# Single-row carry between blocks in the attention pass, a deeper gather ring in the collecting pass, and grouped semaphore release in the projection pass

A Trainium2 kernel in raw Bass, reviewed for correctness before it was run.

## The reference

~~~python
import numpy as np
import jax
import jax.numpy as jnp
def _softmax(x, axis=-1):
    return jax.nn.softmax(x, axis=axis)
def _gelu(x):
    return jax.nn.gelu(x, approximate=True)
def _silu(x):
    return jax.nn.silu(x)
def _sigmoid(x):
    return jax.nn.sigmoid(x)
def _layernorm(x, axis=-1, eps=1e-05):
    m = jnp.mean(x, axis=axis, keepdims=True)
    v = jnp.var(x, axis=axis, keepdims=True)
    return (x - m) / jnp.sqrt(v + eps)
def _scatter_add(tgt, idx, src, axis=0):
    return tgt.at[idx].add(src)
def _segment_sum(src, seg, n):
    return jax.ops.segment_sum(src, seg, n)
kernel_name = 'mk_gnn_preln_d2_gnn_r8_1e4cef'
def setup_inputs(seed: int=0):
    np.random.seed(seed)
    _w = jnp.asarray
    def _rec_inputs():
        import jax
        import jax.numpy as jnp
        _gk = jax.random.key(seed)
        x = -8.776e-05 + 1 * jax.random.normal(jax.random.fold_in(_gk, 1), (12500, 256), jnp.float32)
        _s = jax.random.randint(jax.random.fold_in(_gk, 2), (100000,), 0, 12500, jnp.int32)
        _d = jax.random.randint(jax.random.fold_in(_gk, 3), (100000,), 0, 12500, jnp.int32)
        _loop = jnp.arange(12500, dtype=jnp.int32)
        src = jnp.concatenate([_s, _d, _loop])
        dst = jnp.concatenate([_d, _s, _loop])
        _o = jnp.argsort(dst, stable=True)
        src = src[_o]
        dst = dst[_o]
        edge_type_16 = jax.random.randint(jax.random.fold_in(_gk, 12), (212500,), 0, 16, jnp.int32)
        edge_weight1 = jax.random.uniform(jax.random.fold_in(_gk, 13), (212500, 1), jnp.float32, 0.0, 1)
        return (x, src, dst, edge_type_16, edge_weight1)
    x, src, dst, edge_type_16, edge_weight1 = _rec_inputs()
    def _L0_gnn_setup():
        import jax, jax.numpy as jnp
        import numpy as np
        N = 2500
        E = 40000
        HID = 256
        HEADS = 8
        HD = HID // HEADS
        key = jax.random.key(seed)
        ks = jax.random.split(key, 12)
        scale = 1.0 / np.sqrt(HID).astype(np.float32)
        def lin_w(k):
            return jax.random.normal(k, (HID, HID), jnp.float32) * scale
        def lin_b(k):
            return jax.random.normal(k, (HID,), jnp.float32) * 0.01
        return {'h': jax.random.normal(ks[0], (N, HID), jnp.float32), 'Wq': lin_w(ks[1]), 'bq': lin_b(ks[2]), 'Wk': lin_w(ks[3]), 'bk': lin_b(ks[4]), 'Wv': lin_w(ks[5]), 'bv': lin_b(ks[6]), 'Wo': lin_w(ks[7]), 'bo': lin_b(ks[8]), 'rows': jax.random.randint(ks[9], (E,), 0, N), 'cols': jax.random.randint(ks[10], (E,), 0, N)}
    _L0_gnn_all = _L0_gnn_setup()
    _L0_gnn_in = {k: v for k, v in _L0_gnn_all.items() if k in ('Wq', 'bq', 'Wk', 'bk', 'Wv', 'bv', 'Wo', 'bo')}
    del _L0_gnn_all
    def _L1_gnn_setup():
        import jax, jax.numpy as jnp
        import numpy as np
        N_NODES = 6250
        N_EDGES = 100000
        NUM_RELS = 16
        FEAT = 256
        OUT = 256
        key = jax.random.key(seed)
        ks = jax.random.split(key, 7)
        h = jax.random.normal(ks[0], (N_NODES, FEAT), dtype=jnp.float32)
        norm = jax.random.uniform(ks[1], (N_EDGES, 1), dtype=jnp.float32)
        weight = jax.random.normal(ks[2], (NUM_RELS, FEAT, OUT), dtype=jnp.float32) * 0.05
        gate_weight = jax.random.normal(ks[3], (NUM_RELS, FEAT, 1), dtype=jnp.float32) * 0.05
        src = jax.random.randint(ks[4], (N_EDGES,), 0, N_NODES)
        dst = jax.random.randint(ks[5], (N_EDGES,), 0, N_NODES)
        rel_type = jax.random.randint(ks[6], (N_EDGES,), 0, NUM_RELS)
        return {'h': h, 'norm': norm, 'weight': weight, 'gate_weight': gate_weight, 'src': src, 'dst': dst, 'rel_type': rel_type}
    _L1_gnn_all = _L1_gnn_setup()
    _L1_gnn_in = {k: v for k, v in _L1_gnn_all.items() if k in ('weight', 'gate_weight')}
    del _L1_gnn_all
    return {'x': x, 'src': src, 'dst': dst, 'edge_type_16': edge_type_16, 'edge_weight1': edge_weight1, 'L0_gnn_Wq': _L0_gnn_in['Wq'], 'L0_gnn_bq': _L0_gnn_in['bq'], 'L0_gnn_Wk': _L0_gnn_in['Wk'], 'L0_gnn_bk': _L0_gnn_in['bk'], 'L0_gnn_Wv': _L0_gnn_in['Wv'], 'L0_gnn_bv': _L0_gnn_in['bv'], 'L0_gnn_Wo': _L0_gnn_in['Wo'], 'L0_gnn_bo': _L0_gnn_in['bo'], 'L1_gnn_weight': _L1_gnn_in['weight'], 'L1_gnn_gate_weight': _L1_gnn_in['gate_weight']}
def reference(x, src, dst, edge_type_16, edge_weight1, L0_gnn_Wq, L0_gnn_bq, L0_gnn_Wk, L0_gnn_bk, L0_gnn_Wv, L0_gnn_bv, L0_gnn_Wo, L0_gnn_bo, L1_gnn_weight, L1_gnn_gate_weight):
    import jax
    import jax.numpy as jnp
    def _L0_gnn_ref(h, Wq, bq, Wk, bk, Wv, bv, Wo, bo, rows, cols):
        import jax, jax.numpy as jnp
        import numpy as np
        N = 2500
        E = 40000
        HID = 256
        HEADS = 8
        HD = HID // HEADS
        n = h.shape[0]
        scaling = HD ** (-0.5)
        q = (h @ Wq + bq).reshape(n, HD, HEADS) * scaling
        k = (h @ Wk + bk).reshape(n, HD, HEADS)
        v = (h @ Wv + bv).reshape(n, HD, HEADS)
        s = jnp.einsum('edh,edh->eh', q[rows], k[cols])
        m = jax.ops.segment_max(s, rows, num_segments=n)
        e = jnp.exp(s - m[rows])
        z = jax.ops.segment_sum(e, rows, num_segments=n)
        attn = e / z[rows]
        out = jax.ops.segment_sum(attn[:, None, :] * v[cols], rows, num_segments=n)
        return out.reshape(n, -1) @ Wo + bo
    def _L1_gnn_ref(h, norm, weight, gate_weight, src, dst, rel_type):
        import jax, jax.numpy as jnp
        import numpy as np
        N_NODES = 6250
        N_EDGES = 100000
        NUM_RELS = 16
        FEAT = 256
        OUT = 256
        n_nodes = h.shape[0]
        all_msg = jnp.einsum('nf,rfo->rno', h, weight)
        msg = all_msg[rel_type, src] * norm
        all_gate = jnp.einsum('nf,rf->rn', h, gate_weight[..., 0])
        gate = jax.nn.sigmoid(all_gate[rel_type, src])[:, None]
        msg = msg * gate
        agg = jax.ops.segment_sum(msg, dst, num_segments=n_nodes)
        return jax.nn.relu(agg)
    h = jnp.maximum(_layernorm(x, axis=-1), 0.0)
    x = x + _L0_gnn_ref(h, L0_gnn_Wq, L0_gnn_bq, L0_gnn_Wk, L0_gnn_bk, L0_gnn_Wv, L0_gnn_bv, L0_gnn_Wo, L0_gnn_bo, src, dst)
    h = jnp.maximum(_layernorm(x, axis=-1), 0.0)
    x = x + _L1_gnn_ref(h, edge_weight1, L1_gnn_weight, L1_gnn_gate_weight, src, dst, edge_type_16)
    return x
_drawn_inputs = setup_inputs
def setup_inputs(seed=0):
    import zlib
    import numpy as np
    out = dict(_drawn_inputs(seed))
    spreads = {}
    factors = {'L0_gnn_bq': 64.0, 'L0_gnn_bk': 64.0, 'L0_gnn_bv': 5.826, 'L0_gnn_bo': 6.444}
    for name, (base, spread) in spreads.items():
        noise = np.random.default_rng([zlib.crc32(name.encode()), seed]).standard_normal(out[name].shape)
        drawn = base * np.exp(spread * noise) if base else spread * noise
        out[name] = jnp.asarray(drawn.astype(out[name].dtype))
    for name, factor in factors.items():
        out[name] = (out[name] * factor).astype(out[name].dtype)
    return out
~~~

## The kernel before

This version passed the check below.

Parts that the change does not touch are left out, as marked.

~~~python
import concourse.bass as bass
from concourse import mybir
from contextlib import ExitStack
F32 = mybir.dt.float32
F32R = mybir.dt.float32r
BF16 = mybir.dt.bfloat16
I32 = mybir.dt.int32
ALU = mybir.AluOpType
ACT = mybir.ActivationFunctionType
AX = mybir.AxisListType
P = 128
D = 256
C = D // P
H = 8
HD = D // H
R = 16
N = 12500
E = 212500
B = 14
PAIRS = B // 2
RING = 3
BLOCKS = -(-E // (P * B))
FULL = E // (P * B)
TAIL = E - FULL * P * B
LAST = BLOCKS - 1
LAST_B = -(-TAIL // P)
LAST_P = TAIL // LAST_B
assert LAST_P * LAST_B == TAIL
TILES = -(-N // P)
COLUMNS = BLOCKS * B
PAD_NODE = 16384
ROW = 2 * D + H
AGG = D + H
EPS = 1e-5
NEG = -3e38
TINY = 1e-30
QG = [4, 4, 4, 2]
assert LAST_B == 9
GROUP_STEPS = 11
WEIGH_STEPS = 13
ANY_SEMS = ("any_ready", "any_filled", "any_kv_in", "any_q_in", "any_max_in", "any_acc_in", "any_max_out",
            "any_written", "any_grouped", "any_weighed", "any_put", "any_exps_got", "any_msg_in", "any_total_in",
            "any_total_out", "any_grouped_c", "any_added", "any_q_taken", "any_q_out")
LIST_SEMS = ("src_in", "weight_in", "rows_in", "scratch_out", "scratch_in", "prev_in", "list_stores")
# ... lines 45 to 53 left out
def step(j, u, by=0):
    k = u + by
    return RING * (j + k // RING) + k % RING, k % RING, j + k // RING
def columns_of(i):
    return LAST_B if i == LAST else B
def groups_of(i):
# ... lines 60 to 65 left out
def build(nc, x, src, dst, etype, eweight, wq, bq, wk, bk, wv, bv, wo, bo, wrel, wgate, out):
    def dram(name, shape, dt):
        return nc.dram_tensor(name, shape, dt, kind="Internal").ap()
# ... lines 69 to 80 left out
    with ExitStack() as whole:
        def keep(name, shape, dt):
            return whole.enter_context(nc.sbuf_tensor(name, shape, dt))
        any_sems = {name: whole.enter_context(nc.semaphore(name)) for name in ANY_SEMS}
        list_sems = {name: whole.enter_context(nc.semaphore(name)) for name in LIST_SEMS}
# ... lines 86 to 108 left out
        late_in = whole.enter_context(nc.semaphore("late_in"))
# ... lines 110 to 115 left out
        messages(nc, x, agg_rows, w_o, b_o, wrel, gate_w, x1_rows, msg_rows, ident, eps)
        collect(nc, msg_rows, x1_rows, iota_row, msg_idx, weight, local, base, low_base, low_shift, out)
        collect_any(nc, any_sems, msg_rows, x1_rows, acc_rows, irregular, ident, iota_row, iota_col, msg_idx, weight, local,
                    base, out)
def project(nc, sems, x, src, dst, etype, eweight, wq, bq, wk, bk, wv, bv, hT_rows, kv_rows, run_flags, local_rows, end_rows,
            fault_rows, ident, iota_row, iota_col, eps, src_idx, msg_idx, weight, local, new_run, not_first, not_last, base,
            low_base, low_shift, is_last, carry_row, irregular, w_q, b_q, ones_row):
    with ExitStack() as ctx:
        def sb(name, shape, dt=F32):
            return ctx.enter_context(nc.sbuf_tensor(name, shape, dt))
        def ps(name, shape, dt=F32):
            return ctx.enter_context(nc.psum_tensor(name, shape, dt))
        def sem(name):
            return ctx.enter_context(nc.semaphore(name))
        w_all = sb("w_all", [P, C, 2 * D])
        w_q_in = sb("w_q_in", [P, C, D])
        w_hi = sb("wp_hi", [P, C, 2 * D], F32R)
        w_lo = sb("wp_lo", [P, C, 2 * D], F32R)
        b_q_in = sb("b_q_in", [1, D])
        b_k_in = sb("b_k_in", [P, D])
        b_kv = sb("b_kv", [P, 2 * D])
        xt = [sb(f"x_two{u}", [P, 2, D]) for u in range(3)]
        stats = sb("stats", [P, 2, 2, 6])
        mv = sb("mv", [P, 2, 2, 2])
        std = sb("std", [P, 2, 2])
        rstd = sb("rstd", [P, 2, 2])
# ... lines 142 to 197 left out
        TWOS = TILES // 2
        LISTS = 5
        TURNS = 7
        OVER = TILES * P - N
        ROUNDS = 16
        DST_LOADS = 16 * (2 + B - LAST_B)
        PLACES, MESSAGES = 1, 3
# ... lines 205 to 267 left out
        def _(pool):
# ... lines 269 to 302 left out
            pool.wait_ge(scratch_out, 48)
            pool.dma_start(fault_row[0:1, :], fault_rows.rearrange("p j -> (p j)").unsqueeze(0)).then_inc(scratch_in, 16)
            pool.wait_ge(weight_in, 32)
            pool.wait_ge(list_stores, 48)
# ... lines 307 to 420 left out
        def _(dve):
# ... lines 422 to 430 left out
            nc.vector.tensor_scalar(ident[:, :], iota_row[:, :], iota_col[:, 0:1], None,
                                    ALU.is_equal).then_inc(consts, 1)
            def moments(j):
                u = j % 2
# ... lines 435 to 441 left out
            def affine(j):
# ... lines 443 to 447 left out
                nc.vector.scalar_tensor_tensor(shift[:, u, :], mv[:, u, :, 0], -1.0, rstd[:, u, :], ALU.mult,
                                               ALU.mult).then_inc(shift_got, 1)
            def low_part(j):
                u = j % 2
# ... lines 452 to 455 left out
            def keys_values(j):
# ... lines 457 to 459 left out
                nc.vector.tensor_tensor(kv[u][:, :, :], kv_ps[u][:, :, :],
                                        b_kv[:, :].unsqueeze(1).broadcast_to([P, 2, 2 * D]), ALU.add).then_inc(kv_got, 1)
            def query_weights():
                for c in range(C):
# ... lines 464 to 479 left out
            def message_rows(half):
                cols = half_rows[half]
                nc.vector.scalar_tensor_tensor(msg_f_rows[:, cols], src_rows[:, cols], float(R), type_rows[:, cols],
                                               ALU.mult, ALU.add).then_inc(row_list_got, 1)
            def list_taken(r):
                dve.wait_ge(turn_put, r + 1)
# ... lines 486 to 497 left out
            def lists(n):
# ... lines 499 to 545 left out
                elif n == 10:
                    laid_all()
                    nc.vector.tensor_scalar(flags[:, :, :], flags[:, :, :], NEG, None, ALU.mult).then_inc(flags_got, 1)
                elif n == 11:
                    fault_marks(0)
# ... lines 551 to 620 left out
def attend(nc, hT_rows, kv_rows, run_flags, local_rows, agg_rows, ident, iota_row, iota_col, src_idx, local, new_run,
           not_first, not_last, base, is_last, carry_row, w_q, b_q, ones_row, wo, bo, wgate, w_o, b_o, gate_w, late_in):
    with ExitStack() as ctx:
        def sb(name, shape, dt=F32):
            return ctx.enter_context(nc.sbuf_tensor(name, shape, dt))
        def ps(name, shape, dt=F32):
            return ctx.enter_context(nc.psum_tensor(name, shape, dt))
        def sem(name):
            return ctx.enter_context(nc.semaphore(name))
# ... lines 630 to 638 left out
        starts = [sb(f"starts{u}", [P, H * B + 1]) for u in range(2)]
        run_fwd = sb("run_fwd", [P, H * B])
        run_max = sb("run_max", [P, H * B])
        list_flags = [sb(f"list_flags{u}", [H, 2 * P + 1]) for u in range(2)]
        list_fwd = sb("list_fwd", [H, 2, 2 * P])
        list_max = sb("list_max", [H, P, 2])
        seg_first = sb("seg_first", [P, H, B])
        seg_last = sb("seg_last", [P, H, B])
        seg_two = sb("seg_two", [P, H, B])
        seg_all = sb("seg_all", [P, H, B])
        arg = sb("arg", [P, H, B])
        drop = sb("drop", [H, 1])
        fade = sb("fade", [P, H])
        sums = [sb(f"sums{u}", [P, AGG]) for u in range(RING)]
        faded = sb("faded", [P, AGG])
        carry_hot = sb("carry_hot", [P, P])
        qe_ps = [ps(f"qe_ps{i}", [P, 4, D]) for i in range(2)]
        sum_ps = ps("sum_ps", [P, AGG])
        small_ps = ps("small_ps", [P, 512])
        q_ps = ps("q_ps", [P, D])
        list_ps = small_ps[0:H, 0:2 * P]
        back_ps = small_ps[:, 256:272].rearrange("p (j h) -> p j h", j=2)
        drop_ps = small_ps[:, 288:288 + H]
        e_ps = small_ps[:, 304:304 + H * B].rearrange("p (h t) -> p h t", h=H)
        kv_in = [[sem(f"kv_in{u}_{g}") for g in range(len(QG))] for u in range(RING)]
        hT_in = [sem(f"hT_in{u}") for u in range(2)]
        q_put, q_hi_got, q_lo_got = sem("q_put"), sem("q_hi_got"), sem("q_lo_got")
        flags_in = [sem(f"flags_in{u}") for u in range(2)]
        wide_in = [sem(f"wide_in{u}") for u in range(2)]
        agg_out = [sem(f"agg_out{u}") for u in range(RING)]
        tables_set = sem("tables_set")
        wide_got, oT_got, qe_put, prod_got = sem("wide_got"), sem("oT_got"), sem("qe_put"), sem("prod_got")
        dist_got, hot_got, starts_got = sem("dist_got"), sem("hot_got"), sem("starts_got")
        fwd_got, run_got = sem("fwd_got"), sem("run_got")
        list_put, lfwd_got, lmax_got = sem("list_put"), sem("lfwd_got"), sem("lmax_got")
        drop_got, back_put = sem("drop_got"), sem("back_put")
        segs_got, arg_got = sem("segs_got"), sem("arg_got")
        exp_got, fade_got, ev_got = sem("exp_got"), sem("fade_got"), sem("ev_got")
        agg_done, sums_got = sem("agg_done"), sem("sums_got")
        carried_got = sem("carried_got")
        block = ctx.enter_context(nc.Block())
        TABLES = 7
        @block.sync
        def _(sp):
            firsts = {}
            def store(i):
                u = i % RING
                sp.wait_ge(sums_got, i + 1)
                if i > 0:
                    sp.wait_ge(agg_out[(i - 1) % RING], 16 * ((i - 1) // RING + 1))
                sp.nop(nofuse=True)
                sp.dma_start(agg_rows[bass.ds(firsts.pop(i), P), :], sums[u][:, :]).then_inc(agg_out[u], 16)
            def loads(i):
                v = i % 2
# ... lines 693 to 702 left out
                sp.dma_start(list_flags[v][:, 0:2 * P],
                             run_flags[i:i + 1, :].broadcast_to([H, 2 * P])).then_inc(flags_in[v], 16)
            sp.wait_ge(tables_set, TABLES)
            for i in range(BLOCKS):
# ... lines 707 to 719 left out
        def _(pool):
            for i in range(BLOCKS):
# ... lines 722 to 724 left out
                for t in range(columns_of(i)):
                    pool.indirect_dma_start(
                        out=kv[u][:, t, 0:2 * D], out_offset=None, in_=kv_rows,
                        in_offset=bass.IndirectOffsetOnAxis(ap=src_idx[:, i, t:t + 1],
                                                            axis=0)).then_inc(kv_in[u][t // QG[0]], 16)
        @block.vector
        def _(dve):
# ... lines 732 to 735 left out
            nc.vector.memset(list_fwd[:, :, :], 0.0).then_inc(tables_set, 1)
            nc.vector.tensor_scalar(minus_row[:, :], iota_col[:, :], -1.0, None, ALU.mult).then_inc(tables_set, 1)
            dve.wait_ge(tables_set, TABLES)
            def product(i, g):
# ... lines 740 to 743 left out
                k = kv[u][:, sum(groups[:g]):sum(groups[:g + 1]), 0:D]
                nc.vector.tensor_tensor(k, k, qe_ps[g % 2][:, 0:groups[g], :], ALU.mult).then_inc(prod_got, 1)
            def query_low(i):
                v = i % 2
# ... lines 748 to 779 left out
            def exponents(i):
                wide = [P, H, B]
                dve.wait_ge(back_put, i + 1)
                nc.vector.tensor_tensor(seg_first[:, :, :], back_ps[:, 0, :].unsqueeze(2).broadcast_to(wide),
                                        not_first[:, i:i + 1, :].broadcast_to(wide), ALU.add).then_inc(segs_got, 1)
                nc.vector.tensor_tensor(seg_last[:, :, :], back_ps[:, 1, :].unsqueeze(2).broadcast_to(wide),
                                        not_last[:, i:i + 1, :].broadcast_to(wide), ALU.add).then_inc(segs_got, 1)
                dve.wait_ge(segs_got, 4 * i + 2)
                nc.vector.tensor_tensor(seg_two[:, :, :], seg_first[:, :, :], seg_last[:, :, :],
# ... lines 789 to 792 left out
                dve.wait_ge(segs_got, 4 * i + 4)
                nc.vector.tensor_tensor(arg[:, :, :], score[:, :, :], seg_all[:, :, :],
                                        ALU.subtract).then_inc(arg_got, 1)
            def weigh(i):
                u = i % RING
                dve.wait_ge(exp_got, i + 1)
                for part in halves_of(i):
                    rows = slice(part[0], part[-1] + 1)
                    v = kv[u][:, rows, D:2 * D].rearrange("p t (d h) -> p t d h", h=H)
                    e = e_ps[:, :, rows].rearrange("p h t -> p t h").unsqueeze(2).broadcast_to([P, len(part), HD, H])
                    nc.vector.tensor_tensor(v, v, e, ALU.mult).then_inc(ev_got, 1)
            def carry(i):
                nc.vector.tensor_scalar(carry_hot[:, :], iota_row[:, :], carry_row[:, i:i + 1], is_last[:, i - 1:i],
                                        ALU.is_equal, ALU.mult)
                dve.wait_ge(fade_got, i + 1)
                dve.wait_ge(sums_got, i)
                nc.vector.tensor_tensor(
                    faded[:, :].rearrange("p (d h) -> p d h", h=H),
                    sums[(i - 1) % RING][:, :].rearrange("p (d h) -> p d h", h=H),
                    fade[:, :].unsqueeze(1).broadcast_to([P, AGG // H, H]), ALU.mult).then_inc(carried_got, 1)
            query_low(0)
            for i in range(BLOCKS + 1):
                if i < BLOCKS:
                    product(i, 0)
                if i > 0:
                    borders(i - 1)
                if i < BLOCKS:
                    product(i, 1)
                if i < LAST:
                    query_low(i + 1)
                if i > 0:
                    exponents(i - 1)
# ... lines 825 to 834 left out
        def _(act):
# ... lines 836 to 848 left out
            def exponentials(i):
                act.wait_ge(arg_got, i + 1)
                nc.scalar.activation(fade[:, :], drop_ps, ACT.Exp).then_inc(fade_got, 1)
                nc.scalar.activation(kv[i % RING][:, :, 2 * D:ROW].rearrange("p t h -> p h t"), arg[:, :, :],
                                     ACT.Exp)
# ... lines 854 to 864 left out
            def run_starts(i):
                nc.scalar.copy(starts[i % 2][:, 0:H * B].rearrange("p (h t) -> p h t", h=H),
                               new_run[:, i:i + 1, :].broadcast_to([P, H, B])).then_inc(starts_got, 1)
            def take_sums(i):
                u = i % RING
                act.wait_ge(agg_done, i + 1)
                wait(act, agg_out[u], 16 * (i // RING))
                nc.scalar.copy(sums[u][:, :], sum_ps[:, :]).then_inc(sums_got, 1)
            act.wait_ge(tables_set, TABLES)
            turned(0)
# ... lines 875 to 889 left out
        def _(pe):
# ... lines 891 to 902 left out
            def add_tiles(i, half):
                u = i % RING
                if half == 0:
                    pe.wait_ge(hot_got, i + 1)
                pe.wait_ge(ev_got, 2 * i + half + 1)
                for t in halves_of(i)[half]:
                    last = nc.tensor.matmul(sum_ps[:, :], onehot[i % 2][:, t, :], kv[u][:, t, D:ROW], start=t == 0,
                                            stop=t == B - 1 and i == 0)
                if half == 0:
                    return
                if i > 0:
                    pe.wait_ge(carried_got, i)
                    last = nc.tensor.matmul(sum_ps[:, :], carry_hot[:, :], faded[:, :], start=False, stop=True)
                last.then_inc(agg_done, 1)
            def list_transposes(i):
                pe.wait_ge(run_got, i + 1)
                runs = run_max[:, :].rearrange("p (h t) -> p h t", h=H)
                nc.tensor.transpose(list_ps[:, 0::2], runs[:, :, 0], ident[:, :])
                nc.tensor.transpose(list_ps[:, 1::2], runs[:, :, B - 1], ident[:, :]).then_inc(list_put, 1)
            def back_transposes(i):
                pe.wait_ge(drop_got, i + 1)
                pe.nop(nofuse=True)
                nc.tensor.matmul(drop_ps, drop[:, 0:1].broadcast_to([H, P]), ident[0:H, 0:H], start=True, stop=True)
                nc.tensor.transpose(back_ps[:, 0, :], list_max[:, :, 0], ident[0:H, 0:H])
                nc.tensor.transpose(back_ps[:, 1, :], list_max[:, :, 1], ident[0:H, 0:H]).then_inc(back_put, 1)
            def queries(i):
                v = i % 2
                pe.wait_ge(hT_in[v], 16 * (i // 2 + 1))
                wait(pe, q_lo_got, i)
                for c in range(C):
                    nc.tensor.matmul(q_ps[:, :], hT_win[v][:, :, c], w_q[:, c, :], start=c == 0, stop=False)
                nc.tensor.matmul(q_ps[:, :], ones_row[:, :], b_q[:, :], start=False, stop=True).then_inc(q_put, 1)
            queries(0)
            expand_q(0, 0)
            expand_q(0, 1)
            queries(1)
            for i in range(BLOCKS + 1):
                if i < BLOCKS:
                    expand_q(i, 2)
                if i > 0:
                    back_transposes(i - 1)
                if i < LAST:
                    expand_q(i, 3)
                if i < LAST:
                    expand_q(i + 1, 0)
                if i > 0:
                    add_tiles(i - 1, 0)
                if i == LAST:
                    list_transposes(i)
                if i > 0:
                    add_tiles(i - 1, 1)
                if i < LAST:
                    list_transposes(i)
                if i < LAST:
                    expand_q(i + 1, 1)
                if i < LAST - 1:
                    queries(i + 2)
def messages(nc, x, agg_rows, w_o, b_o, wrel, gate_w, x1_rows, msg_rows, ident, eps):
    with ExitStack() as ctx:
        def sb(name, shape, dt=F32):
            return ctx.enter_context(nc.sbuf_tensor(name, shape, dt))
        def ps(name, shape, dt=F32):
            return ctx.enter_context(nc.psum_tensor(name, shape, dt))
        def sem(name):
            return ctx.enter_context(nc.semaphore(name))
        PARTS = 4
# ... lines 969 to 1011 left out
        G = R // 2
# ... lines 1013 to 1016 left out
        def _(sp):
# ... lines 1018 to 1028 left out
            def store(j, u):
# ... lines 1030 to 1038 left out
                for half in range(2):
# ... lines 1040 to 1042 left out
                    sp.nop(nofuse=True)
                    sp.dma_start(msg_view[bass.ds(row0(i), P), rels, :], msg[:, u, rels, :]).then_inc(msg_out[u], 16)
            rounds(sp, store, TILES, 2)
            for u in range(2):
# ... lines 1047 to 1049 left out
        def _(dve):
            def attention(i, j, u):
                dve.wait_ge(agg_in[u], 32 * (j + 1))
                nc.vector.tensor_scalar(inv[:, u, :], agg[:, u, D:AGG], TINY, None, ALU.max).then_inc(inv_got, 1)
                dve.wait_ge(inv_got, 3 * i + 1)
                nc.vector.reciprocal(inv[:, u, :], inv[:, u, :]).then_inc(inv_got, 1)
                dve.wait_ge(inv_got, 3 * i + 2)
                wait(dve, attT_put, i)
                nc.vector.tensor_tensor(
                    att[:, :].rearrange("p (d h) -> p d h", h=H), agg[:, u, 0:D].rearrange("p (d h) -> p d h", h=H),
                    inv[:, u, :].unsqueeze(1).broadcast_to([P, HD, H]), ALU.mult).then_inc(att_got, 1)
                wait(dve, x1_got, i)
                nc.vector.tensor_tensor(xb[:, :], xt[:, u, :], b_o[:, :], ALU.add).then_inc(inv_got, 1)
# ... lines 1063 to 1074 left out
            def affine(i):
# ... lines 1076 to 1079 left out
                nc.vector.scalar_tensor_tensor(shift[:, :], mv[:, 0:1], -1.0, rstd[:, :], ALU.mult,
                                               ALU.mult).then_inc(shift_got, 1)
            def gates_summed(i, u):
                dve.wait_ge(gate_put, i + 1)
# ... lines 1084 to 1137 left out
        def _(act):
# ... lines 1139 to 1182 left out
            def weights_high(part):
                rels = part_rels[part]
                act.wait_ge(rel_in[part], 16 * C)
                nc.scalar.copy(w_hi[:, :, rels, :], msg[:, :, rels, :]).then_inc(w_hi_got, 1)
            nc.scalar.copy(gate_hi, gate_w[:, :, :]).then_inc(w_hi_got, 1)
            attention_turned(0)
# ... lines 1189 to 1198 left out
        def _(pe):
# ... lines 1200 to 1233 left out
            def body(j, u):
                i = 2 * j + u
                i1, u1 = i + 1, 1 - u
                for g in range(G):
# ... lines 1238 to 1240 left out
                    split_products(big_ps[g % 4][:, :, :], u, lambda c: w_hi[:, c, 2 * g:2 * g + 2, :],
                                   lambda c: w_lo[:, c, 2 * g:2 * g + 2, :]).then_inc(big_put, 1)
                    if at(i, TILES - 1):
                        continue
# ... lines 1245 to 1252 left out
            attention_turned(0)
            output(0)
            hidden_turned(0)
            pe.wait_ge(w_lo_got, 1)
            gates(0, 0)
            rounds(pe, body, TILES, 2)
def collect(nc, msg_rows, x1_rows, iota_row, msg_idx, weight, local, base, low_base, low_shift, out):
    with ExitStack() as ctx:
        def sb(name, shape, dt=F32):
            return ctx.enter_context(nc.sbuf_tensor(name, shape, dt))
        def sem(name):
            return ctx.enter_context(nc.semaphore(name))
        msg = [sb(f"msg_in{u}", [P, B, D]) for u in range(RING)]
        x1 = [sb(f"x1_in{u}", [P, D]) for u in range(RING)]
        hot = [sb(f"hot{u}", [P, B, P]) for u in range(RING)]
        onward = [sb(f"onward{u}", [P, P]) for u in range(RING)]
        low_local = sb("low_local", [P, BLOCKS, B])
        below = sb("below", [P, BLOCKS])
        sums = [sb(f"sums_c{u}", [P, D]) for u in range(RING)]
        result = [sb(f"result{u}", [P, D]) for u in range(RING)]
        sum_ps = [ctx.enter_context(nc.psum_tensor(f"sum_ps_c{u}", [P, D], F32)) for u in range(RING)]
        msg_here = [sem(f"msg_here{u}") for u in range(RING)]
        x1_in = [sem(f"x1_landed{u}") for u in range(RING)]
        out_done = [sem(f"out_done{u}") for u in range(RING)]
        hot_got, onward_got = sem("hot_got_c"), sem("onward_got")
        sum_done, sums_got, result_got = sem("sum_done"), sem("sums_got_c"), sem("result_got")
        low_local_got = sem("low_local_got")
        block = ctx.enter_context(nc.Block())
        @block.sync
        def _(sp):
            def store(i, j, u):
                wait(sp, result_got, i + 1)
                sp.nop(nofuse=True)
                if not isinstance(i, int) or i > 0:
# ... lines 1287 to 1296 left out
                sp.dma_start(x1[u][:, :], x1_rows[bass.ds(first, P), :]).then_inc(x1_in[u], 16)
                if not isinstance(i, int) or i >= RING:
                    store(i - RING, j - 1, u)
            rounds(sp, body, BLOCKS, RING)
            for i in range(BLOCKS - RING, BLOCKS):
                store(i, i // RING, i % RING)
            for u in range(RING):
                sp.wait_ge(out_done[u], 16 * len(range(u, BLOCKS, RING)))
        @block.gpsimd
        def _(pool):
            def body(j, u):
                i, _, _ = step(j, u)
                wait(pool, sum_done, i - 2)
                pool.nop(nofuse=True)
                for t in range(columns_of(i)):
                    pool.indirect_dma_start(
                        out=msg[u][:, t, :], out_offset=None, in_=msg_rows,
                        in_offset=bass.IndirectOffsetOnAxis(ap=msg_idx[:, i, t:t + 1],
                                                            axis=0)).then_inc(msg_here[u], 16)
            rounds(pool, body, BLOCKS, RING)
        @block.vector
        def _(dve):
            local_flat = low_local[:, :, :].rearrange("p s b -> p (s b)")
            weight_flat = weight[:, :, :].rearrange("p s b -> p (s b)")
            def finish(i, j, u):
                wait(dve, sums_got, i + 1)
                wait(dve, x1_in[u], 16 * (j + 1))
                if not isinstance(j, int) or j > 0:
                    dve.wait_ge(out_done[u], 16 * j)
                nc.vector.scalar_tensor_tensor(result[u][:, :], sums[u][:, :], 0.0, x1[u][:, :], ALU.max,
                                               ALU.add).then_inc(result_got, 1)
            def body(j, u):
                i, _, _ = step(j, u)
                wait(dve, sum_done, i - 2)
                for t in range(columns_of(i)):
                    last = nc.vector.tensor_scalar(hot[u][:, t, :], iota_row[:, :],
# ... lines 1333 to 1335 left out
                if not (isinstance(i, int) and i == 0):
                    ip, up, jp = step(j, u, -1)
                    nc.vector.tensor_scalar(onward[u][:, :], iota_row[:, :], low_shift[:, bass.ds(i, 1)], None,
                                            ALU.is_equal).then_inc(onward_got, 1)
                    finish(ip, jp, up)
            nc.vector.tensor_tensor(below[:, :], base[:, :], low_base[:, :], ALU.subtract).then_inc(low_local_got, 1)
# ... lines 1342 to 1349 left out
        def _(act):
            def body(j, u):
                i, _, _ = step(j, u)
                act.wait_ge(sum_done, i + 1)
                wait(act, result_got, i - 2)
                nc.scalar.copy(sums[u][:, :], sum_ps[u][:, :]).then_inc(sums_got, 1)
            rounds(act, body, BLOCKS, RING)
        @block.tensor
        def _(pe):
            def body(j, u):
                i, _, _ = step(j, u)
                wait(pe, hot_got, i + 1)
                wait(pe, sums_got, i - 2)
                pe.wait_ge(msg_here[u], 16 * (B * j + columns_of(i)))
                for t in range(columns_of(i)):
                    last = nc.tensor.matmul(sum_ps[u][:, :], hot[u][:, t, :], msg[u][:, t, :], start=t == 0,
                                            stop=t == B - 1 and isinstance(i, int) and i == 0)
                if not (isinstance(i, int) and i == 0):
                    wait(pe, onward_got, i)
                    wait(pe, sums_got, i)
                    last = nc.tensor.matmul(sum_ps[u][:, :], onward[u][:, :], sums[(u - 1) % RING][:, :], start=False,
                                            stop=True)
                last.then_inc(sum_done, 1)
            rounds(pe, body, BLOCKS, RING)
def group_tiles(sb, tag):
    return {"dst_all": sb("dst_all" + tag, [P, COLUMNS]),
            "ones": sb("ones" + tag, [P, P]), "before": sb("before_it" + tag, [P, P]),
            "spare": sb("spare" + tag, [P, 1]),
# ... lines 1378 to 1382 left out
            "slot": sb("slot" + tag, [P, 1], I32)}
def group_setup(nc, g, local, base, iota_row, iota_col, ready):
    nc.vector.tensor_tensor(g["dst_all"].rearrange("p (s b) -> p s b", b=B), local[:, :, :],
                            base[:, :].unsqueeze(2).broadcast_to([P, BLOCKS, B]), ALU.add).then_inc(ready, 1)
    nc.vector.memset(g["ones"][:, :], 1.0).then_inc(ready, 1)
    nc.vector.tensor_scalar(g["before"][:, :], iota_row[:, :], iota_col[:, 0:1], None, ALU.is_lt).then_inc(ready, 1)
    nc.vector.tensor_scalar(g["spare"][:, :], iota_col[:, 0:1], float(N), None, ALU.add).then_inc(ready, 1)
def group_column(nc, dve, k, g, grouped, written, put, put_before, puts, idx, ident, spread_ps):
    wait(dve, written, 16 * k)
    dve.nop(nofuse=True)
# ... lines 1393 to 1411 left out
    nc.vector.scalar_tensor_tensor(g["offset"][:, :], g["node"][:, :], g["spare"][:, 0:1], g["leads"][:, :],
                                   ALU.subtract, ALU.mult).then_inc(grouped, 1)
    dve.wait_ge(grouped, GROUP_STEPS * k + 9)
    nc.vector.tensor_tensor(g["slot"][:, :], g["offset"][:, :], g["spare"][:, :], ALU.add).then_inc(grouped, 1)
# ... lines 1416 to 1429 left out
def attend_any(nc, sems, hT_rows, q_rows, w_q, b_q, ones_row, kv_rows, agg_rows, max_rows, irregular, ident, iota_row, iota_col, src_idx, local, base):
    with ExitStack() as ctx:
        def sb(name, shape, dt=F32):
            return ctx.enter_context(nc.sbuf_tensor(name, shape, dt))
# ... lines 1434 to 1453 left out
        spread_ps = ctx.enter_context(nc.psum_tensor("spread_ps_a", [P, P], F32))
        scores_ps = ctx.enter_context(nc.psum_tensor("scores_ps_a", [P, H, P], F32))
        sum_ps = ctx.enter_context(nc.psum_tensor("sum_ps_a", [P, AGG], F32))
        q_ps = ctx.enter_context(nc.psum_tensor("q_ps_a", [P, D], F32))
# ... lines 1458 to 1467 left out
        def _(pool):
            with pool.If(pool.value_load(irregular[0:1, 0:1], min_val=0, max_val=1) > 0):
# ... lines 1470 to 1480 left out
                def body(k):
# ... lines 1482 to 1491 left out
                    pool.indirect_dma_start(out=max_rows, out_offset=bass.IndirectOffsetOnAxis(ap=g["slot"][:, 0:1],
                                            axis=0), in_=new_max[:, :], in_offset=None).then_inc(max_out, 16)
                    pool.wait_ge(max_out, 16 * k + 16)
                    pool.nop(nofuse=True)
                    pool.indirect_dma_start(out=agg_rows, out_offset=bass.IndirectOffsetOnAxis(ap=g["slot"][:, 0:1],
                                            axis=0), in_=acc[:, :], in_offset=None).then_inc(written, 16)
                columns(pool, body)
                pool.wait_ge(written, 16 * COLUMNS)
            pool.nop(nofuse=True)
        @block.vector
        def _(dve):
            with dve.If(dve.value_load(irregular[0:1, 0:1], min_val=0, max_val=1) > 0):
# ... lines 1504 to 1512 left out
                def body(k):
                    group_column(nc, dve, k, g, grouped, written, put, TILES, 3, src_idx, ident, spread_ps)
                    dve.wait_ge(q_in, 16 * (TILES + k) + 16)
                    dve.wait_ge(kv_in, 16 * k + 16)
                    nc.vector.tensor_tensor(prod[:, :], qf[:, :], kv[:, 0:D], ALU.mult).then_inc(weighed, 1)
                    dve.wait_ge(weighed, WEIGH_STEPS * k + 1)
                    nc.vector.tensor_reduce(score[:, :], prod[:, :].rearrange("p (h d) -> p h d", h=H), AX.X,
# ... lines 1520 to 1543 left out
                    nc.vector.tensor_tensor(vals[:, 0:D].rearrange("p (d h) -> p d h", h=H),
                                            kv[:, D:2 * D].rearrange("p (d h) -> p d h", h=H),
                                            exps[:, 1, :].unsqueeze(1).broadcast_to([P, HD, H]), ALU.mult
                                            ).then_inc(weighed, 1)
                    nc.vector.tensor_copy(vals[:, D:AGG], exps[:, 1, :]).then_inc(weighed, 1)
                    dve.wait_ge(acc_in, 16 * k + 16)
                    nc.vector.tensor_tensor(acc[:, :].rearrange("p (d h) -> p d h", h=H),
# ... lines 1551 to 1554 left out
                    dve.wait_ge(put, TILES + 3 * k + 3)
                    nc.vector.tensor_tensor(acc[:, :], acc[:, :], sum_ps[:, :], ALU.add).then_inc(weighed, 1)
                columns(dve, body)
            dve.nop(nofuse=True)
# ... lines 1559 to 1567 left out
        def _(pe):
            with pe.If(pe.value_load(irregular[0:1, 0:1], min_val=0, max_val=1) > 0):
                pe.wait_ge(ready, 6)
                with pe.Fori(0, TILES) as i:
                    pe.wait_ge(q_in, 16 * i + 16)
                    pe.nop(nofuse=True)
                    for c in range(C):
                        nc.tensor.matmul(q_ps[:, :], hT[:, :, c], w_q[:, c, :], start=c == 0, stop=False)
                    nc.tensor.matmul(q_ps[:, :], ones_row[:, :], b_q[:, :], start=False, stop=True).then_inc(put, 1)
                def body(k):
                    pe.wait_ge(grouped, GROUP_STEPS * k + 3)
# ... lines 1579 to 1591 left out
def collect_any(nc, sems, msg_rows, x1_rows, acc_rows, irregular, ident, iota_row, iota_col, msg_idx, weight, local, base,
                out):
    with ExitStack() as ctx:
        def sb(name, shape, dt=F32):
            return ctx.enter_context(nc.sbuf_tensor(name, shape, dt))
# ... lines 1597 to 1605 left out
        spread_ps = ctx.enter_context(nc.psum_tensor("spread_ps_c", [P, P], F32))
        sum_ps = ctx.enter_context(nc.psum_tensor("sum_ps_any", [P, D], F32))
# ... lines 1608 to 1615 left out
        def _(pool):
            with pool.If(pool.value_load(irregular[0:1, 0:1], min_val=0, max_val=1) > 0):
                pool.wait_ge(ready, 6 + 5)
                fill(pool, acc_rows, D, blank, filled, 2)
                def body(k):
# ... lines 1621 to 1629 left out
                    pool.indirect_dma_start(out=acc_rows, out_offset=bass.IndirectOffsetOnAxis(ap=g["slot"][:, 0:1],
                                            axis=0), in_=acc[:, :], in_offset=None).then_inc(written, 16)
                columns(pool, body)
                pool.wait_ge(written, 16 * COLUMNS)
                def finish(i):
                    wait(pool, written, 16 * (COLUMNS + i))
                    pool.nop(nofuse=True)
                    pool.dma_start(acc[:, :], acc_rows[bass.ds(row0(i), P), :]).then_inc(acc_in, 16)
                    pool.dma_start(x1[:, :], x1_rows[bass.ds(row0(i), P), :]).then_inc(msg_in, 16)
                    pool.wait_ge(added, 2 * COLUMNS + i + 1)
                    pool.nop(nofuse=True)
# ... lines 1641 to 1648 left out
        def _(dve):
            with dve.If(dve.value_load(irregular[0:1, 0:1], min_val=0, max_val=1) > 0):
# ... lines 1651 to 1654 left out
                def body(k):
                    group_column(nc, dve, k, g, grouped, written, put, put_before, 2, msg_idx, ident, spread_ps)
                    dve.wait_ge(msg_in, 16 * k + 16)
                    nc.vector.tensor_scalar(scaled[:, :], msg[:, :], weight_flat[:, bass.ds(k, 1)], None, ALU.mult
                                            ).then_inc(added, 1)
# ... lines 1660 to 1684 left out
def kernel(**inputs):
# ... lines 1686 to 1694 left out
    args = [nc.dram_tensor("in_" + name, arrays[name].shape, mybir.dt.from_np(arrays[name].dtype),
                           kind="ExternalInput").ap() for name in names]
    out = nc.dram_tensor("out_rows", [N, D], F32, kind="ExternalOutput").ap()
# ... lines 1698 to 1701 left out
~~~

## The change

The attention pass should stop scaling and masking a whole 128-row tile to carry one node's partial sum into the next block. A one-column matmul picks the last node's row, VectorE scales that single row, and a one-deep matmul adds it to the next block's sums. The collecting pass gets six message buffers in place of three, so that the indirect gathers can run further ahead of the matmuls. The projection pass allocates its semaphores directly and clears and frees them in one call at its end.

~~~diff
--- before.py
+++ after.py
@@ -18,8 +18,9 @@
 E = 212500
 B = 14
 PAIRS = B // 2
 RING = 3
+DEEP = 6
 BLOCKS = -(-E // (P * B))
 FULL = E // (P * B)
 TAIL = E - FULL * P * B
 LAST = BLOCKS - 1
@@ -124,10 +125,13 @@
         def sb(name, shape, dt=F32):
             return ctx.enter_context(nc.sbuf_tensor(name, shape, dt))
         def ps(name, shape, dt=F32):
             return ctx.enter_context(nc.psum_tensor(name, shape, dt))
+        sems_here = []
+        ctx.callback(lambda: nc.clear_and_free_semaphores(sems_here))
         def sem(name):
-            return ctx.enter_context(nc.semaphore(name))
+            sems_here.append(nc.alloc_semaphore(name))
+            return sems_here[-1]
         w_all = sb("w_all", [P, C, 2 * D])
         w_q_in = sb("w_q_in", [P, C, D])
         w_hi = sb("wp_hi", [P, C, 2 * D], F32R)
         w_lo = sb("wp_lo", [P, C, 2 * D], F32R)
@@ -647,19 +651,20 @@
         seg_two = sb("seg_two", [P, H, B])
         seg_all = sb("seg_all", [P, H, B])
         arg = sb("arg", [P, H, B])
         drop = sb("drop", [H, 1])
-        fade = sb("fade", [P, H])
+        fade = sb("fade", [1, H])
         sums = [sb(f"sums{u}", [P, AGG]) for u in range(RING)]
-        faded = sb("faded", [P, AGG])
-        carry_hot = sb("carry_hot", [P, P])
+        carried = sb("carried", [1, AGG])
+        carry_hot = sb("carry_hot", [1, P])
         qe_ps = [ps(f"qe_ps{i}", [P, 4, D]) for i in range(2)]
         sum_ps = ps("sum_ps", [P, AGG])
         small_ps = ps("small_ps", [P, 512])
+        carry_ps = ps("carry_ps", [1, AGG])
         q_ps = ps("q_ps", [P, D])
         list_ps = small_ps[0:H, 0:2 * P]
         back_ps = small_ps[:, 256:272].rearrange("p (j h) -> p j h", j=2)
-        drop_ps = small_ps[:, 288:288 + H]
+        drop_ps = small_ps[0:1, 288:288 + H]
         e_ps = small_ps[:, 304:304 + H * B].rearrange("p (h t) -> p h t", h=H)
         kv_in = [[sem(f"kv_in{u}_{g}") for g in range(len(QG))] for u in range(RING)]
         hT_in = [sem(f"hT_in{u}") for u in range(2)]
         q_put, q_hi_got, q_lo_got = sem("q_put"), sem("q_hi_got"), sem("q_lo_got")
@@ -674,9 +679,9 @@
         drop_got, back_put = sem("drop_got"), sem("back_put")
         segs_got, arg_got = sem("segs_got"), sem("arg_got")
         exp_got, fade_got, ev_got = sem("exp_got"), sem("fade_got"), sem("ev_got")
         agg_done, sums_got = sem("agg_done"), sem("sums_got")
-        carried_got = sem("carried_got")
+        carry_put, carried_got = sem("carry_put"), sem("carried_got")
         block = ctx.enter_context(nc.Block())
         TABLES = 7
         @block.sync
         def _(sp):
@@ -801,16 +806,15 @@
                     v = kv[u][:, rows, D:2 * D].rearrange("p t (d h) -> p t d h", h=H)
                     e = e_ps[:, :, rows].rearrange("p h t -> p t h").unsqueeze(2).broadcast_to([P, len(part), HD, H])
                     nc.vector.tensor_tensor(v, v, e, ALU.mult).then_inc(ev_got, 1)
             def carry(i):
-                nc.vector.tensor_scalar(carry_hot[:, :], iota_row[:, :], carry_row[:, i:i + 1], is_last[:, i - 1:i],
-                                        ALU.is_equal, ALU.mult)
+                nc.vector.tensor_scalar(carry_hot[0:1, :], iota_row[0:1, :], carry_row[0:1, i:i + 1], None,
+                                        ALU.is_equal)
                 dve.wait_ge(fade_got, i + 1)
-                dve.wait_ge(sums_got, i)
+                dve.wait_ge(carry_put, i)
                 nc.vector.tensor_tensor(
-                    faded[:, :].rearrange("p (d h) -> p d h", h=H),
-                    sums[(i - 1) % RING][:, :].rearrange("p (d h) -> p d h", h=H),
-                    fade[:, :].unsqueeze(1).broadcast_to([P, AGG // H, H]), ALU.mult).then_inc(carried_got, 1)
+                    carried[:, :].rearrange("o (d h) -> o d h", h=H), carry_ps[:, :].rearrange("o (d h) -> o d h", h=H),
+                    fade[:, :].unsqueeze(1).broadcast_to([1, AGG // H, H]), ALU.mult).then_inc(carried_got, 1)
             query_low(0)
             for i in range(BLOCKS + 1):
                 if i < BLOCKS:
                     product(i, 0)
@@ -911,19 +915,23 @@
                 if half == 0:
                     return
                 if i > 0:
                     pe.wait_ge(carried_got, i)
-                    last = nc.tensor.matmul(sum_ps[:, :], carry_hot[:, :], faded[:, :], start=False, stop=True)
+                    last = nc.tensor.matmul(sum_ps[:, :], carry_hot[0:1, :], carried[0:1, :], start=False, stop=True)
                 last.then_inc(agg_done, 1)
+            def take_carry(i):
+                pe.wait_ge(sums_got, i + 1)
+                nc.tensor.matmul(carry_ps[:, :], is_last[:, i:i + 1], sums[i % RING][:, :], start=True,
+                                 stop=True).then_inc(carry_put, 1)
             def list_transposes(i):
                 pe.wait_ge(run_got, i + 1)
                 runs = run_max[:, :].rearrange("p (h t) -> p h t", h=H)
                 nc.tensor.transpose(list_ps[:, 0::2], runs[:, :, 0], ident[:, :])
                 nc.tensor.transpose(list_ps[:, 1::2], runs[:, :, B - 1], ident[:, :]).then_inc(list_put, 1)
             def back_transposes(i):
                 pe.wait_ge(drop_got, i + 1)
                 pe.nop(nofuse=True)
-                nc.tensor.matmul(drop_ps, drop[:, 0:1].broadcast_to([H, P]), ident[0:H, 0:H], start=True, stop=True)
+                nc.tensor.transpose(drop_ps, drop[:, :], ident[0:H, 0:H])
                 nc.tensor.transpose(back_ps[:, 0, :], list_max[:, :, 0], ident[0:H, 0:H])
                 nc.tensor.transpose(back_ps[:, 1, :], list_max[:, :, 1], ident[0:H, 0:H]).then_inc(back_put, 1)
             def queries(i):
                 v = i % 2
@@ -942,8 +950,10 @@
                 if i > 0:
                     back_transposes(i - 1)
                 if i < LAST:
                     expand_q(i, 3)
+                if i > 1:
+                    take_carry(i - 2)
                 if i < LAST:
                     expand_q(i + 1, 0)
                 if i > 0:
                     add_tiles(i - 1, 0)
@@ -1261,18 +1271,18 @@
         def sb(name, shape, dt=F32):
             return ctx.enter_context(nc.sbuf_tensor(name, shape, dt))
         def sem(name):
             return ctx.enter_context(nc.semaphore(name))
-        msg = [sb(f"msg_in{u}", [P, B, D]) for u in range(RING)]
+        msg = [sb(f"msg_in{u}", [P, B, D]) for u in range(DEEP)]
         x1 = [sb(f"x1_in{u}", [P, D]) for u in range(RING)]
         hot = [sb(f"hot{u}", [P, B, P]) for u in range(RING)]
         onward = [sb(f"onward{u}", [P, P]) for u in range(RING)]
         low_local = sb("low_local", [P, BLOCKS, B])
         below = sb("below", [P, BLOCKS])
         sums = [sb(f"sums_c{u}", [P, D]) for u in range(RING)]
         result = [sb(f"result{u}", [P, D]) for u in range(RING)]
         sum_ps = [ctx.enter_context(nc.psum_tensor(f"sum_ps_c{u}", [P, D], F32)) for u in range(RING)]
-        msg_here = [sem(f"msg_here{u}") for u in range(RING)]
+        msg_here = [sem(f"msg_here{u}") for u in range(DEEP)]
         x1_in = [sem(f"x1_landed{u}") for u in range(RING)]
         out_done = [sem(f"out_done{u}") for u in range(RING)]
         hot_got, onward_got = sem("hot_got_c"), sem("onward_got")
         sum_done, sums_got, result_got = sem("sum_done"), sem("sums_got_c"), sem("result_got")
@@ -1305,15 +1315,15 @@
         @block.gpsimd
         def _(pool):
             def body(j, u):
                 i, _, _ = step(j, u)
-                wait(pool, sum_done, i - 2)
+                wait(pool, sum_done, i - DEEP + 1)
                 pool.nop(nofuse=True)
                 for t in range(columns_of(i)):
                     pool.indirect_dma_start(
-                        out=msg[u][:, t, :], out_offset=None, in_=msg_rows,
+                        out=msg[i % DEEP][:, t, :], out_offset=None, in_=msg_rows,
                         in_offset=bass.IndirectOffsetOnAxis(ap=msg_idx[:, i, t:t + 1],
-                                                            axis=0)).then_inc(msg_here[u], 16)
+                                                            axis=0)).then_inc(msg_here[i % DEEP], 16)
             rounds(pool, body, BLOCKS, RING)
         @block.vector
         def _(dve):
             local_flat = low_local[:, :, :].rearrange("p s b -> p (s b)")
@@ -1359,11 +1369,11 @@
             def body(j, u):
                 i, _, _ = step(j, u)
                 wait(pe, hot_got, i + 1)
                 wait(pe, sums_got, i - 2)
-                pe.wait_ge(msg_here[u], 16 * (B * j + columns_of(i)))
+                pe.wait_ge(msg_here[i % DEEP], 16 * (B * (i // DEEP) + columns_of(i)))
                 for t in range(columns_of(i)):
-                    last = nc.tensor.matmul(sum_ps[u][:, :], hot[u][:, t, :], msg[u][:, t, :], start=t == 0,
+                    last = nc.tensor.matmul(sum_ps[u][:, :], hot[u][:, t, :], msg[i % DEEP][:, t, :], start=t == 0,
                                             stop=t == B - 1 and isinstance(i, int) and i == 0)
                 if not (isinstance(i, int) and i == 0):
                     wait(pe, onward_got, i)
                     wait(pe, sums_got, i)
~~~

## The check

The check is the build for the chip, then a run in the instruction-level simulator with its race detector on. The run must end, and the outputs must be finite and agree with the reference within bounds. The ways it can end:

A. it passes
B. a data race: two accesses to the same memory (SBUF, PSUM or DRAM) that nothing orders, a PSUM bank conflict among them
C. a semaphore race: a wait that different increments can meet, or an increment or clear that is not ordered with a wait and can change what the wait sees
D. deadlock or hang: instructions wait on each other for ever, whether the build finds the cycle, the simulator stops, or the run times out
E. NaN or inf turns up in an output or on the way
F. wrong values: finite, but they differ from the reference by more than the check allows
G. a read of memory that was never written or still holds another tile's data, or an access out of bounds
H. the build refuses the kernel: no space, an operand or instruction that the hardware rules do not allow, or a check of the builder such as low-precision accumulation
I. the chip stops the program with an error

## The review, before the run

**Carry chain in `attend`.** `take_carry(i)` waits `sums_got >= i + 1`, reads `sums[i % RING]` and writes `carry_ps`. `carry(i)` on VectorE waits `carry_put >= i` and `fade_got >= i + 1`. `add_tiles(i, 1)` then waits `carried_got >= i`.
- Calls: `if i > 1: take_carry(i - 2)` with i up to 119 gives blocks 0 to 117. Carries are needed for blocks 1 to 118, so 118 puts meet 118 waits.
- `carry_ps` has one copy. TensorE rewrites it in `take_carry(i)` only after its own wait on `carried_got >= i`, which follows the read in `carry(i)`. Safe.
- `carried` is rewritten in `carry(i + 1)` after `carry_put >= i + 1`. That needs `sums_got >= i + 1`, so `agg_done >= i + 1`, so the matmul that read it has ended. Safe.
- `sums[u]` is overwritten by `take_sums(i + 3)` after `agg_done >= i + 4`. That increment comes later in TensorE order than `take_carry(i)`. Safe.
- `carry_hot` is still written before the waits of `carry`. Any protection comes from earlier VectorE waits such as `back_put`, and the change leaves those alone.
- `sum_ps` reuse becomes stricter: TensorE now waits for `sums_got` itself before `add_tiles(i, 0)`.

**Deadlock.** In TensorE round i+1, `take_carry(i - 1)` stands after `back_transposes(i)` and `expand_q(i + 1, 3)`. The latter should need only `product(i + 1, 1)`, which VectorE issues before `exponents(i)`. ScalarE's `take_sums(i - 1)` needs `agg_done >= i` from the previous round. The old `carry` also waited for `sums_got`, so that copy cannot hang on VectorE work behind the carry. Between the new wait and `add_tiles(i, 1)`, TensorE issues only `expand_q(i + 2, 0)` and half a block of sums (plus `list_transposes` in one round), and the copy should need none of these. No cycle found.

**PSUM.** `qe_ps` takes four banks; `sum_ps`, `small_ps`, `carry_ps` and `q_ps` take one each. That is exactly eight, the count on the Trainium skill's "PSUM — Partial Sum Buffer" page. `carry_ps` has its bank alone, so `start=True` clears nobody else's written-bits. The one-row transpose into `drop_ps` accumulates nothing.

**Shapes and values.** `drop [H, 1]` transposes to `[1, H]`, which matches `fade [1, H]`. 264 splits as 33 by 8. The scaling reads one PSUM and one SBUF operand. The K=1 matmul has the same form as `ones_row` with `b_q`. `is_last` selects columns 0 to 117, as before. Reading `carry_row[0:1, i:i + 1]` assumes one value for all partitions. The name and the old mask by `is_last` fit that, but its computation is not shown. If it varied by partition as a row shift would, the results would be wrong.

**Collect ring.** Gather i waits `sum_done >= i - 5`, so block i-6, the last user of the slot, is finished. `msg_here[i % 6]` must reach `16 * (14 * (i // 6) + columns_of(i))`. Only block 118 is short, and it is the last visit to slot 4. All increments of a slot are awaited before its next gathers start.

`msg` grows to 6 × 14,336 = 86,016 bytes per partition. With the rest of `collect` that is about 125 KB. Visible kept tables come to roughly 58 KB, so the total is under the 208 KiB of the skill's "SBUF — State Buffer" page.

`msg[i % DEEP]` indexes a Python list, so `rounds` must unroll. The `isinstance(i, int)` guards hint at symbolic counters in the past. The bare `msg_idx[:, i, t:t + 1]` and the little room in the omitted helper lines fit an unrolled loop.

**Project semaphores.** The callback is registered before the block, so it runs after the block's exit. A release of one list should match the separate releases, provided both keep the clear ordered before the numbers are reused. The code shown does not contain that ordering. This place deserves the least trust, followed by the uniformity of `carry_row`.

Chances: A 0.57, B 0.06, C 0.12, D 0.06, E 0.01, F 0.08, G 0.02, H 0.07, I 0.01.

Forecast: A.

## The result

The version failed with a semaphore race.

~~~text
SemaphoreRace: SP (I-3321) waits for semaphore $151 tables_set >= 7 but is not ordered after Pool (I-3316) (cleared it to 0), which can make it false again: on hardware the wait may pass before that, after it, or never.
~~~

## The repair

A later version passed the same check. Against the failing version:

~~~diff
--- before.py
+++ after.py
@@ -121,19 +121,19 @@
 def project(nc, sems, x, src, dst, etype, eweight, wq, bq, wk, bk, wv, bv, hT_rows, kv_rows, run_flags, local_rows, end_rows,
             fault_rows, ident, iota_row, iota_col, eps, src_idx, msg_idx, weight, local, new_run, not_first, not_last, base,
             low_base, low_shift, is_last, carry_row, irregular, w_q, b_q, ones_row):
     with ExitStack() as ctx:
         def sb(name, shape, dt=F32):
             return ctx.enter_context(nc.sbuf_tensor(name, shape, dt))
         def ps(name, shape, dt=F32):
             return ctx.enter_context(nc.psum_tensor(name, shape, dt))
         sems_here = []
-        ctx.callback(lambda: nc.clear_and_free_semaphores(sems_here))
+        ctx.callback(lambda: (nc.clear_and_free_semaphores(sems_here), nc.all_engine_barrier()))
         def sem(name):
             sems_here.append(nc.alloc_semaphore(name))
             return sems_here[-1]
         w_all = sb("w_all", [P, C, 2 * D])
         w_q_in = sb("w_q_in", [P, C, D])
         w_hi = sb("wp_hi", [P, C, 2 * D], F32R)
         w_lo = sb("wp_lo", [P, C, 2 * D], F32R)
         b_q_in = sb("b_q_in", [1, D])
         b_k_in = sb("b_k_in", [P, D])
~~~

## Why

The fault is in the semaphore release of `project`. Before the change each semaphore came from `ctx.enter_context(nc.semaphore(name))`. The new version allocates with `nc.alloc_semaphore(name)` and releases them all with `ctx.callback(lambda: nc.clear_and_free_semaphores(sems_here))`.

An `ExitStack` unwinds last in, first out. The callback is registered at the top of `project`, before the tensors, so it runs after everything entered later on `ctx` has been closed. It clears the semaphores and returns their numbers, and nothing follows it. The message names Pool as the engine that did the clear.

`attend` then allocates its own semaphores and can receive a number that `project` has just freed. Among them is `tables_set = sem("tables_set")`. SP in `attend` issues `sp.wait_ge(tables_set, TABLES)` with `TABLES = 7`, which matches the message's wait on `tables_set >= 7`.

No semaphore or barrier ties SP's wait to Pool's clear. Two bad orders follow:

- SP waits first. The semaphore still holds the value `project` left, and if that is 7 or more, the wait can pass before the tables are set.
- `attend` increments first. VectorE's visible increments include `nc.vector.memset(list_fwd[:, :, :], 0.0).then_inc(tables_set, 1)`. If increments land before the clear, the clear wipes them, and the count can stop short of 7.

These are the message's outcomes: the wait "may pass before that, after it, or never".

The repair changes one line: the callback becomes `(nc.clear_and_free_semaphores(sems_here), nc.all_engine_barrier())`. The barrier is issued after the clear and before any instruction of the next phase, so every engine's later waits and increments are ordered behind the clear. It supplies the missing order between the engines, so it cures the fault and does not merely silence the check.

The repair diff touches nothing else. The single-row carry in `attend` and the `DEEP` ring in `collect` stay as they were and pass the same check, so neither had a part in the failure.

The evidence does not settle how `nc.semaphore` releases its semaphore on exit. The earlier version passed, but the mechanism is not visible. That number 151 belonged to `project` is inferred from the clear, the change and the repair; the message does not say it. Whether a narrower order, such as only SP and the engines that increment waiting for Pool, would also pass is not run.

## On a chip

It could do harm on a chip. The Trainium skill's "Trainium Architecture — The Big Picture" says each engine runs its own instruction stream and synchronises only through semaphores, so SP could pass on a stale count, or increments could be wiped and the waits on 7 never be met. The tool message says the same of hardware; no chip run is shown.

## The review in hindsight

The review found the place and forecast otherwise. It named the project semaphores as the part that "deserves the least trust" and gave C 0.12, yet chose A.

The step left unfinished is "A release of one list should match the separate releases, provided both keep the clear ordered before the numbers are reused." The match hung on a proviso that was not followed through. The next sentence, "The code shown does not contain that ordering", was already the finding, and it was set aside as a doubt.

The code allowed one more step. The review had worked out that the callback "runs after the block's exit". It follows that whatever order the block's end gives lies before the clear and cannot place the clear ahead of `attend`. The callback's lambda holds a single call with no barrier beside it; what that call does inside is not shown, so this raises a strong suspicion and is not a proof. Asking which waits could be among the first to touch a recycled number leads to `sp.wait_ge(tables_set, TABLES)`, which stands ahead of SP's loop over the blocks; the message then showed the clear to be on another engine, Pool.

The conclusions on the carry chain, the collect ring and the PSUM banks, and the reading of `carry_row` at partition 0, are not contradicted: the repaired version keeps that code and passes.

## What to carry to other kernels

When a change replaces scoped semaphores with manual allocation and one bulk clear, treat the clear as an instruction on one engine and find what orders every other engine after it. A barrier ahead of the clear can protect the old phase's last uses but does not supply this order; there must also be an order between the clear and the first wait or increment on a reused number. Look at the opening waits and increments of the next phase, since those can be the first to meet a recycled semaphore.
